# A change to a kernel

A Trainium2 kernel in Tile for eight cores. Each change is traced through the code before it is run; then its result is given, and at the end why.

## The inputs

From the reference program:

~~~python
kernel_name = 'mk_flamingo_gated_d1_seqx_r8_f7473f'
~~~

The reference program's inputs, by name, type and shape, before any split over the cores:

~~~text
x: bfloat16 [8, 256, 128]
ctx_512: bfloat16 [8, 64, 64]
g_xattn: bfloat16 [1]
g_ffn: bfloat16 [1]
L0_xattn_Wk: bfloat16 [128, 128]
L0_xattn_bk: bfloat16 [128]
L0_xattn_Wq: bfloat16 [128, 128]
L0_xattn_bq: bfloat16 [128]
L0_xattn_Wv: bfloat16 [128, 128]
L0_xattn_bv: bfloat16 [128]
L0_xattn_Wck: bfloat16 [64, 128]
L0_xattn_bck: bfloat16 [128]
L0_xattn_Wcq: bfloat16 [128, 128]
L0_xattn_bcq: bfloat16 [128]
L0_xattn_Wcv: bfloat16 [64, 128]
L0_xattn_bcv: bfloat16 [128]
L0_xattn_Wp: bfloat16 [128, 128]
L0_xattn_bp: bfloat16 [128]
L0_ffn_Wr: bfloat16 [128, 8]
L0_ffn_br: bfloat16 [8]
L0_ffn_ln_g: bfloat16 [128]
L0_ffn_ln_b: bfloat16 [128]
L0_ffn_W1: bfloat16 [8, 128, 512]
L0_ffn_b1: bfloat16 [8, 512]
L0_ffn_W2: bfloat16 [8, 512, 128]
L0_ffn_b2: bfloat16 [8, 128]
~~~

## The kernel

This version passes the check below. Lines that stand in the diff are not repeated here, as marked.

~~~python
# ... lines 1 to 16 stand in the diff
    var = (np.arange(128) // 8) % 4
    cf = np.zeros((128, 32), np.float32)
    for j in range(4):
        cf[:, j] = var == j
    cf[:, 4] = (var == 0) | (var == 1)
    cf[:, 5] = (var == 2) | (var == 3)
    cf[:, 6] = (var == 0) | (var == 2)
    cf[:, 7] = (var == 1) | (var == 3)
# ... lines 25 to 88 stand in the diff
        V.memset(zrow[:], 0.0)
        va = cp.tile([128, 2, 16, 9], F16, name="va")
        V.memset(va[:], 1.0)
        vcx = cp.tile([128, 4, 2, 2, 9], F16, name="vcx")
# ... lines 93 to 284 stand in the diff
            S.activation(ex[:], lg[:], AF.Exp, bias=nm[:, 0:1], accum_out=sm[:])
            gt = wk.tile([128, 2], F32, name="gt")
            V.reciprocal(gt[:, 0:1], sm[:])
# ... lines 288 to 338 stand in the diff
            with tc.collective(replica_groups=groups, shared_outs=[every[t][:]], sems=1) as cc:
# ... lines 340 to 345 stand in the diff
~~~

## The check

Each version is built for the chip and then run in the instruction-level simulator with its race detector on. The run must end, and the outputs must be finite and agree with the reference within bounds. A version can fail by a data race, a semaphore race, a deadlock, NaN or inf, wrong values, a read of memory that it has not written, or a refusal by the build. The simulator fills memory that was never written with NaN and refuses most reads of bytes that still belong to an earlier tile. Tile gives a tile its slot at its first write; tiles of one tag take their slots in the order in which the code first writes them, while other ready work may be reordered; a deadlock over slots is found when the kernel is built.

## Change 1, to the kernel above

~~~diff
--- before.py
+++ after.py
@@ -1,16 +1,18 @@
-import ml_dtypes
 import numpy as np
 from concourse import mybir
 F32, F16, B16 = mybir.dt.float32, mybir.dt.float16, mybir.dt.bfloat16
-AF, OP, AX = mybir.ActivationFunctionType, mybir.AluOpType, mybir.AxisListType
+AF, OP = mybir.ActivationFunctionType, mybir.AluOpType
 EPS = 1e-5
-SHIFT = 2.5
+EPS2 = EPS * EPS / (1.0 + EPS)
+CLN = float((1.0 + EPS) ** -0.5)
+SHIFT = 3.5
 SCALE = float(1.0 / np.sqrt(8.0))
-DVE_EXPERTS = (1, 3, 5, 7)
+DVE_EXPERTS = ((0, 1, 2, 4, 6), (0, 2, 4, 6))
 def input_shard_spec():
     s = ("core_a", "core_b", "hbm")
     return {"x": (s, None, None), "ctx_512": (s, None, None)}
 def kernel(tc, ins, outs):
+    from contextlib import ExitStack
     nc = tc.nc
     V, S, G, T = nc.vector, nc.scalar, nc.gpsimd, nc.tensor
     out = outs[0]
@@ -25,64 +27,55 @@
     cf[:, 8:16] = np.arange(8)[None]
     cf[:, 16] = -SHIFT
     cf[:, 17] = -0.5
+    cf[:, 18] = 0.5
+    c16 = np.zeros((128, 256), np.float16)
+    c16[:, 0:128] = np.eye(128)
+    c16[:, 128:256] = np.where(np.arange(128)[:, None] > np.arange(128)[None], -60000.0, 0.0)
     cf_d = nc.inline_tensor(cf, name="cf")
     id32_d = nc.inline_tensor(np.eye(128, dtype=np.float32), name="id32")
-    id16_d = nc.inline_tensor(np.eye(128, dtype=np.float16), name="id16")
-    idb_d = nc.inline_tensor(np.eye(128, dtype=ml_dtypes.bfloat16), name="idb")
+    c16_d = nc.inline_tensor(c16, name="c16")
     W = {k: ins["L0_xattn_" + k] for k in ("Wk", "Wq", "Wv", "Wck", "Wcq", "Wcv", "Wp")}
     bia = {k: ins["L0_xattn_" + k] for k in ("bk", "bq", "bv", "bck", "bcq", "bcv", "bp")}
     Fn = {k: ins["L0_ffn_" + k] for k in ("Wr", "br", "ln_g", "ln_b", "W1", "b1", "W2", "b2")}
-    from contextlib import ExitStack
     with ExitStack() as es:
         cp = es.enter_context(tc.sbuf_pool(name="const", bufs=1))
         wk = es.enter_context(tc.sbuf_pool(name="work", bufs=2))
-        pp = es.enter_context(tc.sbuf_pool(name="probs", bufs=20))
+        pp = es.enter_context(tc.sbuf_pool(name="probs", bufs=16))
         hp = es.enter_context(tc.sbuf_pool(name="hid", bufs=4))
         ps = es.enter_context(tc.psum_pool(name="ps", bufs=4))
-        pm = es.enter_context(tc.psum_pool(name="pm", bufs=1))
-        py = es.enter_context(tc.psum_pool(name="py", bufs=1))
-        pe = es.enter_context(tc.psum_pool(name="pe", bufs=1))
-        px = es.enter_context(tc.psum_pool(name="px", bufs=1))
+        pa = es.enter_context(tc.psum_pool(name="pa", bufs=1))
+        pe = es.enter_context(tc.psum_pool(name="pe", bufs=2))
+        es.enter_context(tc.manual_schedule())
         def load(eng, shape, dtype, src, name):
             t = cp.tile(shape, dtype, name=name)
             eng.dma_start(out=t[:], in_=src)
             return t
-        x_sb = load(nc.sync, [128, 2, 128], B16, ins["x"][0].rearrange("(t p) c -> p t c", p=128), "x_sb")
-        id16 = load(S, [128, 128], F16, id16_d[:, :], "id16")
-        wq = load(nc.sync, [128, 128], B16, W["Wq"][:, :], "wq")
+        SY = nc.sync
+        def powr(o, i, eps, col):
+            ve = wk.tile([128, 1], F32, name="ve")
+            G.tensor_scalar(ve[:], i, eps, None, OP.add)
+            G.tensor_tensor(o, ve[:], cst[:, col : col + 1], OP.pow)
+        rows = cp.tile([6, 128], B16, name="rows")
+        rb = cp.tile([1, 384], B16, name="rb")
+        def row(eng, i, n):
+            eng.dma_start(out=rows[i : i + 1, :], in_=n[:].unsqueeze(0))
+        x_sb = load(SY, [128, 2, 128], B16, ins["x"][0].rearrange("(t p) c -> p t c", p=128), "x_sb")
+        k16 = load(S, [128, 256], F16, c16_d[:, :], "k16")
+        row(G, 0, bia["bq"])
+        wkk = load(SY, [128, 128], B16, W["Wk"][:, :], "wk")
         cst = load(S, [128, 32], F32, cf_d[:, :], "cst")
-        rows = cp.tile([38, 128], B16, name="rows")
-        for i, (n, eng) in enumerate((("bq", G), ("bk", G), ("bcq", G), ("bck", G))):
-            eng.dma_start(out=rows[32 + i : 33 + i, :], in_=bia[n][:].unsqueeze(0))
-        S.dma_start(out=rows[0:32, :], in_=Fn["b1"][:, :].rearrange("e (c f) -> (e c) f", f=128))
-        for i, n in enumerate(("ln_g", "ln_b")):
-            S.dma_start(out=rows[36 + i : 37 + i, :], in_=Fn[n][:].unsqueeze(0))
-        idb = load(nc.sync, [128, 128], B16, idb_d[:, :], "idb")
-        wkk = load(nc.sync, [128, 128], B16, W["Wk"][:, :], "wk")
+        row(G, 1, bia["bk"])
+        wq = load(SY, [128, 128], B16, W["Wq"][:, :], "wq")
+        row(G, 2, bia["bcq"])
         ctx = load(S, [64, 64], B16, ins["ctx_512"][0], "ctx")
-        wv = load(nc.sync, [128, 128], B16, W["Wv"][:, :], "wv")
-        wcq = load(nc.sync, [128, 128], B16, W["Wcq"][:, :], "wcq")
-        wck = load(G, [64, 128], B16, W["Wck"][:, :], "wck")
-        wcv = load(G, [64, 128], B16, W["Wcv"][:, :], "wcv")
-        rb = cp.tile([1, 384], B16, name="rb")
-        G.dma_start(out=rb[:, 0:128], in_=bia["bv"][:].unsqueeze(0))
-        G.dma_start(out=rb[:, 128:256], in_=bia["bcv"][:].unsqueeze(0))
-        wp = load(nc.sync, [128, 128], B16, W["Wp"][:, :], "wp")
-        G.dma_start(out=rb[:, 256:384], in_=bia["bp"][:].unsqueeze(0))
-        gg = cp.tile([128, 2], B16, name="gg")
-        G.dma_start(out=gg[:, 0:1], in_=ins["g_xattn"][:].unsqueeze(0).to_broadcast([128, 1]))
-        G.dma_start(out=gg[:, 1:2], in_=ins["g_ffn"][:].unsqueeze(0).to_broadcast([128, 1]))
-        id32 = load(nc.sync, [128, 128], F32, id32_d[:, :], "id32")
-        w1 = cp.tile([128, 8, 512], B16, name="w1")
-        w2 = cp.tile([128, 8, 4, 128], B16, name="w2")
-        for a in range(0, 8, 4):
-            nc.sync.dma_start(out=w1[:, a : a + 4, :], in_=Fn["W1"][a : a + 4].rearrange("e d f -> d e f"))
-            nc.sync.dma_start(
-                out=w2[:, a : a + 4, :, :], in_=Fn["W2"][a : a + 4].rearrange("e (c f) d -> f e c d", f=128)
-            )
-        wr = load(G, [128, 8], B16, Fn["Wr"][:, :], "wr")
-        brb = load(G, [128, 8], B16, Fn["br"][:].unsqueeze(0).to_broadcast([128, 8]), "brb")
-        b2r = load(G, [1, 1024], B16, Fn["b2"][:, :].rearrange("e d -> (e d)").unsqueeze(0), "b2r")
+        wcq = load(SY, [128, 128], B16, W["Wcq"][:, :], "wcq")
+        wck = load(S, [64, 128], B16, W["Wck"][:, :], "wck")
+        row(G, 3, bia["bck"])
+        row(S, 4, Fn["ln_g"])
+        row(SY, 5, Fn["ln_b"])
+        wv = load(SY, [128, 128], B16, W["Wv"][:, :], "wv")
+        wcv = load(S, [64, 128], B16, W["Wcv"][:, :], "wcv")
+        id16, mneg = k16[:, 0:128], k16[:, 128:256]
         ones = cp.tile([1, 128], F16, name="ones")
         V.memset(ones[:], 1.0)
         zrow = cp.tile([1, 288], F16, name="zrow")
@@ -93,192 +86,190 @@
         V.memset(vcx[:], 0.0)
         V.memset(vcx[0:64, :, :, 0, 8:9], 1.0)
         V.memset(vcx[64:128, :, :, 1, 8:9], 1.0)
-        th = cp.tile([128, 2], F32, name="th")
-        S.activation(th[:], gg[:], AF.Tanh)
-        wr32 = cp.tile([128, 8], F32, name="wr32")
-        G.tensor_copy(wr32[:], wr[:])
-        bpt = cp.tile([1, 128], F16, name="bpt")
-        V.tensor_scalar(bpt[:], rb[:, 256:384], th[0:1, 0:1], None, OP.mult)
-        rowsT_ps = pm.tile([128, 38], B16, name="rowsT_ps", tag="m")
-        T.transpose(rowsT_ps[:], rows[:], idb[0:38, 0:38])
-        rowsT = cp.tile([128, 38], F32, name="rowsT")
-        V.tensor_copy(rowsT[:], rowsT_ps[:])
-        nb16 = cp.tile([128, 32], F16, name="nb16")
-        V.tensor_scalar(nb16[:], rowsT[:, 0:32], -1.0, None, OP.mult)
-        pb16 = cp.tile([128, 32], F16, name="pb16")
-        V.tensor_copy(pb16[:], rowsT[:, 0:32])
-        bqm = cp.tile([128, 4], F32, name="bqm")
-        V.tensor_scalar(bqm[:], cst[:, 0:4], rowsT[:, 32:33], None, OP.mult)
-        bcm = cp.tile([128, 4], F32, name="bcm")
-        V.tensor_scalar(bcm[:, 0:2], cst[:, 4:6], rowsT[:, 34:35], None, OP.mult)
-        V.tensor_scalar(bcm[:, 2:4], cst[:, 6:8], rowsT[:, 35:36], None, OP.mult)
+        warm = cp.tile([1, 2], F32, name="warm")
+        S.activation(warm[:, 0:1], ones[:, 0:1], AF.Exp)
         st = cp.tile([128, 2, 6], F32, name="st")
-        mv = cp.tile([128, 2, 2], F32, name="mv")
-        rs = cp.tile([128, 2], F32, name="rs")
-        ve = cp.tile([128, 2], F32, name="ve")
+        mv = [cp.tile([128, 2], F32, name=f"mv{t}") for t in range(2)]
+        rs = [cp.tile([128, 1], F32, name=f"rs{t}") for t in range(2)]
+        xn = [cp.tile([128, 128], F16, name=f"xn{t}") for t in range(2)]
+        xnT = cp.tile([128, 256], F16, name="xnT")
         for t in range(2):
             V.bn_stats(st[:, t, :], x_sb[:, t, :])
-            V.bn_aggr(mv[:, t, :], st[:, t, :])
-        V.tensor_scalar(ve[:], mv[:, :, 1], EPS, None, OP.add)
-        G.tensor_tensor(rs[:], ve[:], cst[:, 17:18].to_broadcast([128, 2]), OP.pow)
-        xn = cp.tile([128, 2, 128], F16, name="xn")
-        xt_ps = pm.tile([128, 256], F16, name="xt_ps", tag="m")
-        for t in range(2):
-            V.tensor_scalar(xn[:, t, :], x_sb[:, t, :], mv[:, t, 0:1], rs[:, t : t + 1], OP.subtract, OP.mult)
-            T.transpose(xt_ps[:, t * 128 : t * 128 + 128], xn[:, t, :], id16[:])
-        xnT = cp.tile([128, 256], F16, name="xnT")
-        V.tensor_copy(xnT[:], xt_ps[:])
-        ctxT_ps = pm.tile([64, 64], B16, name="ctxT_ps", tag="m")
-        T.transpose(ctxT_ps[:], ctx[:], idb[0:64, 0:64])
+            V.bn_aggr(mv[t][:], st[:, t, :])
+            powr(rs[t][:], mv[t][:, 1:2], EPS, 17)
+        rT_ps = ps.tile([128, 6], F32, name="rT_ps", tag="s")
+        T.matmul(rT_ps[:], rows[:], id16[0:6, 0:6], start=True, stop=True)
+        rowsT = cp.tile([128, 6], F32, name="rowsT")
+        S.copy(rowsT[:], rT_ps[:])
+        cT_ps = ps.tile([64, 64], F32, name="cT_ps", tag="s")
+        T.matmul(cT_ps[:], ctx[:], id16[0:64, 0:64], start=True, stop=True)
         ctxT = cp.tile([64, 2, 64], B16, name="ctxT")
-        V.tensor_copy(ctxT[:], ctxT_ps[:].unsqueeze(1).to_broadcast([64, 2, 64]))
-        q_ps = ps.tile([128, 256], F32, name="q_ps", tag="s")
-        T.matmul(q_ps[:], wq[:], xnT[:], start=True, stop=True)
-        k_ps = ps.tile([128, 256], F32, name="k_ps", tag="s")
-        T.matmul(k_ps[:], wkk[:], xnT[:], start=True, stop=True)
+        S.copy(ctxT[:], cT_ps[:].unsqueeze(1).to_broadcast([64, 2, 64]))
+        xT_ps = [ps.tile([128, 128], F32, name=f"xT_ps{t}", tag="s") for t in range(2)]
+        for t in range(2):
+            V.tensor_scalar(xn[t][:], x_sb[:, t, :], mv[t][:, 0:1], rs[t][:], OP.subtract, OP.mult)
+            T.matmul(xT_ps[t][:], xn[t][:], id16, start=True, stop=True)
+            S.copy(xnT[:, t * 128 : t * 128 + 128], xT_ps[t][:])
+        G.dma_start(out=rb[:, 0:128], in_=bia["bv"][:].unsqueeze(0))
+        G.dma_start(out=rb[:, 128:256], in_=bia["bcv"][:].unsqueeze(0))
+        gg = cp.tile([128, 2], B16, name="gg")
+        G.dma_start(out=gg[:, 0:1], in_=ins["g_xattn"][:].unsqueeze(0).to_broadcast([128, 1]))
+        G.dma_start(out=rb[:, 256:384], in_=bia["bp"][:].unsqueeze(0))
+        G.dma_start(out=gg[:, 1:2], in_=ins["g_ffn"][:].unsqueeze(0).to_broadcast([128, 1]))
+        wr = load(G, [128, 8], B16, Fn["Wr"][:, :], "wr")
+        brb = load(G, [128, 8], B16, Fn["br"][:].unsqueeze(0).to_broadcast([128, 8]), "brb")
+        b1r = load(G, [8, 512], B16, Fn["b1"][:, :], "b1r")
+        b2r = load(G, [8, 128], B16, Fn["b2"][:, :], "b2r")
+        wp = load(SY, [128, 128], B16, W["Wp"][:, :], "wp")
+        id32 = load(SY, [128, 128], F32, id32_d[:, :], "id32")
+        w1 = cp.tile([128, 8, 512], B16, name="w1")
+        w2 = cp.tile([128, 8, 4, 128], B16, name="w2")
+        for a in range(0, 8, 4):
+            SY.dma_start(out=w1[:, a : a + 4, :], in_=Fn["W1"][a : a + 4].rearrange("e d f -> d e f"))
+            SY.dma_start(
+                out=w2[:, a : a + 4, :, :], in_=Fn["W2"][a : a + 4].rearrange("e (p c) d -> p e c d", c=4)
+            )
         qm = [cp.tile([128, 4, 128], F16, name=f"qm{t}") for t in range(2)]
         kT = cp.tile([128, 256], F16, name="kT")
-        S.activation(kT[:], k_ps[:], AF.Identity, bias=rowsT[:, 33:34])
-        for t in range(2):
-            for j in range(4):
-                src = q_ps[:, t * 128 : t * 128 + 128]
-                if j % 2 == 0:
-                    V.tensor_scalar(qm[t][:, j, :], src, cst[:, j : j + 1], bqm[:, j : j + 1], OP.mult, OP.add)
-                else:
-                    S.activation(qm[t][:, j, :], src, AF.Identity, bias=bqm[:, j : j + 1], scale=cst[:, j : j + 1])
-        kc_ps = ps.tile([128, 64], F32, name="kc_ps", tag="s")
-        T.matmul(kc_ps[:], wck[:], ctxT[:, 0, :], start=True, stop=True)
+        qcm = cp.tile([128, 2, 256], F16, name="qcm")
         kcm = cp.tile([128, 2, 64], F16, name="kcm")
-        for s in range(2):
-            V.tensor_scalar(kcm[:, s, :], kc_ps[:], cst[:, 6 + s : 7 + s], bcm[:, 2 + s : 3 + s], OP.mult, OP.add)
-        qc_ps = ps.tile([128, 256], F32, name="qc_ps", tag="s")
-        T.matmul(qc_ps[:], wcq[:], xnT[:], start=True, stop=True)
-        qcm = cp.tile([128, 2, 256], F16, name="qcm")
-        for s in range(2):
-            V.tensor_scalar(qcm[:, s, :], qc_ps[:], cst[:, 4 + s : 5 + s], bcm[:, s : s + 1], OP.mult, OP.add)
-        for kb in range(2):
+        def proj_qk(t):
+            c = slice(t * 128, t * 128 + 128)
+            k_ps = ps.tile([128, 128], F32, name="k_ps", tag="s")
+            T.matmul(k_ps[:], wkk[:], xnT[:, c], start=True, stop=True)
+            q_ps = ps.tile([128, 128], F32, name="q_ps", tag="s")
+            T.matmul(q_ps[:], wq[:], xnT[:, c], start=True, stop=True)
+            S.activation(kT[:, c], k_ps[:], AF.Identity, bias=rowsT[:, 1:2])
+            V.scalar_tensor_tensor(
+                qm[t][:], q_ps[:].unsqueeze(1).to_broadcast([128, 4, 128]), rowsT[:, 0:1],
+                cst[:, 0:4].unsqueeze(2).to_broadcast([128, 4, 128]), OP.add, OP.mult,
+            )
+        def proj_kc():
+            kc_ps = ps.tile([128, 64], F32, name="kc_ps", tag="s")
+            T.matmul(kc_ps[:], wck[:], ctxT[:, 0, :], start=True, stop=True)
+            V.scalar_tensor_tensor(
+                kcm[:], kc_ps[:].unsqueeze(1).to_broadcast([128, 2, 64]), rowsT[:, 3:4],
+                cst[:, 6:8].unsqueeze(2).to_broadcast([128, 2, 64]), OP.add, OP.mult,
+            )
+        def proj_qc():
+            qc_ps = ps.tile([128, 256], F32, name="qc_ps", tag="s")
+            T.matmul(qc_ps[:], wcq[:], xnT[:], start=True, stop=True)
+            V.scalar_tensor_tensor(
+                qcm[:], qc_ps[:].unsqueeze(1).to_broadcast([128, 2, 256]), rowsT[:, 2:3],
+                cst[:, 4:6].unsqueeze(2).to_broadcast([128, 2, 256]), OP.add, OP.mult,
+            )
+        def proj_v(kb):
             v_ps = ps.tile([128, 128], F32, name="v_ps", tag="s")
             T.matmul(v_ps[:], ones[:], rb[:, 0:128], start=True, stop=False)
             T.matmul(v_ps[:], xnT[:, kb * 128 : kb * 128 + 128], wv[:], start=False, stop=True)
             V.tensor_copy(va[:, kb, :, 0:8], v_ps[:].rearrange("p (h d) -> p h d", d=8))
-        vc_ps = ps.tile([128, 128], F32, name="vc_ps", tag="s")
-        T.matmul(vc_ps[:], ones[:], rb[:, 128:256], start=True, stop=False)
-        T.matmul(vc_ps[:], ctxT[:].rearrange("c a k -> c (a k)"), wcv[:], start=False, stop=True)
-        vcv = vc_ps[:].rearrange("p (ra s d) -> p ra s d", s=2, d=8)
-        for s in range(2):
-            pr = slice(64 * s, 64 * s + 64)
-            V.tensor_copy(vcx[pr, :, :, s, 0:8].rearrange("p r a d -> p (r a) d"), vcv[pr, :, s, :])
-        b2c = cp.tile([1, 1024], F16, name="b2c")
-        for hf in range(2):
-            c_ps = pe.tile([1, 512], F32, name="c_ps", tag="y")
-            T.matmul(c_ps[:], ones[:, 0:1], b2r[:, hf * 512 : hf * 512 + 512], start=True, stop=False, skip_group_check=True)
-            for e in range(4 * hf, 4 * hf + 4):
-                if e in DVE_EXPERTS:
-                    for c in range(4):
-                        col = (e % 4) * 128
-                        T.matmul(
-                            c_ps[:, col : col + 128], pb16[:, 4 * e + c : 4 * e + c + 1], w2[:, e, c, :],
-                            start=False, stop=False, skip_group_check=True,
-                        )
-            V.tensor_copy(b2c[:, hf * 512 : hf * 512 + 512], c_ps[:])
-        x2 = px.tile([128, 2, 128], F32, name="x2")
-        T.matmul(x2[:], idb[:], x_sb[:], start=True, stop=False, skip_group_check=True)
-        T.matmul(
-            x2[:], ones[:], bpt[:].unsqueeze(1).to_broadcast([1, 2, 128]), start=False, stop=False, skip_group_check=True
-        )
+        def proj_vc():
+            vc_ps = ps.tile([128, 128], F32, name="vc_ps", tag="s")
+            T.matmul(vc_ps[:], ones[:], rb[:, 128:256], start=True, stop=False)
+            T.matmul(vc_ps[:], ctxT[:].rearrange("c a k -> c (a k)"), wcv[:], start=False, stop=True)
+            vcv = vc_ps[:].rearrange("p (ra s d) -> p ra s d", s=2, d=8)
+            for s in range(2):
+                pr = slice(64 * s, 64 * s + 64)
+                V.tensor_copy(vcx[pr, :, :, s, 0:8].rearrange("p r a d -> p (r a) d"), vcv[pr, :, s, :])
         def probs(lhsT, rhs, diag):
             s_ps = ps.tile([128, 512], F32, name="s_ps", tag="s")
-            T.matmul(s_ps[:], lhsT, rhs, start=True, stop=True)
+            if diag:
+                T.matmul(
+                    s_ps[:], id16, mneg.unsqueeze(1).to_broadcast([128, 4, 128]), start=True, stop=False
+                )
+            T.matmul(s_ps[:], lhsT, rhs, start=not diag, stop=True)
             p = pp.tile([128, 512], F16, name="p", tag="p")
             S.activation(p[:], s_ps[:], AF.Exp, bias=cst[:, 16:17], scale=SCALE)
-            if diag:
-                pv = p[:].rearrange("p (h q) -> p h q", h=4)
-                G.affine_select(
-                    pv, pv, [[0, 4], [1, 128]], OP.is_ge, 0.0, base=0, channel_multiplier=-1
+            return p
+        def sp(t, kb, r):
+            return probs(
+                kT[32 * r : 32 * r + 32, kb * 128 : kb * 128 + 128],
+                qm[t][32 * r : 32 * r + 32, :, :].rearrange("p j q -> p (j q)"),
+                t == kb,
+            )
+        def cpr(r):
+            return probs(
+                kcm[32 * r : 32 * r + 32, :, :].rearrange("p a k -> p (a k)"),
+                qcm[32 * r : 32 * r + 32, :, :].rearrange("p a q -> p (a q)"),
+                False,
+            )
+        A = [pa.tile([128, 512], F32, name=f"A{t}") for t in range(2)]
+        Y = [a[:, 0:288].rearrange("p (h d) -> p h d", d=9) for a in A]
+        X2 = [a[:, 256:384] for a in A]
+        def yzero(t):
+            T.matmul(A[t][:, 0:288], ones[:], zrow[:], start=True, stop=False, skip_group_check=True)
+        def pv_self(t, kb, r, p):
+            for j in range(4):
+                T.matmul(
+                    Y[t][:, 4 * r + j, :], p[:, j * 128 : j * 128 + 128], va[:, kb, 4 * r + j, :],
+                    start=False, stop=False, skip_group_check=True,
                 )
-            return p
-        def self_probs(t, kb):
-            return [
-                probs(
-                    kT[32 * r : 32 * r + 32, kb * 128 : kb * 128 + 128],
-                    qm[t][32 * r : 32 * r + 32, :, :].rearrange("p j q -> p (j q)"),
-                    t == kb,
+        def pv_cross(t, r, p):
+            for a in range(2):
+                i = 16 + 4 * r + 2 * a
+                T.matmul(
+                    Y[t][:, i : i + 2, :], p[:, a * 256 + t * 128 : a * 256 + t * 128 + 128], vcx[:, r, a, :, :],
+                    start=False, stop=False, skip_group_check=True,
                 )
-                for r in range(4)
-            ]
-        def cross_probs():
-            return [
-                probs(
-                    kcm[32 * r : 32 * r + 32, :, :].rearrange("p a k -> p (a k)"),
-                    qcm[32 * r : 32 * r + 32, :, :].rearrange("p a q -> p (a q)"),
-                    False,
-                )
-                for r in range(4)
-            ]
-        def attend(t, selfp, crossp):
-            y = py.tile([128, 32, 9], F32, name="y_ps", tag="yy")
-            T.matmul(y[:].rearrange("p a b -> p (a b)"), ones[:], zrow[:], start=True, stop=False, skip_group_check=True)
-            for kb in range(t + 1):
-                for r in range(4):
-                    for j in range(4):
-                        T.matmul(
-                            y[:, 4 * r + j, :], selfp[kb][r][:, j * 128 : j * 128 + 128], va[:, kb, 4 * r + j, :],
-                            start=False, stop=False, skip_group_check=True,
-                        )
-            for r in range(4):
-                for a in range(2):
-                    i = 16 + 4 * r + 2 * a
-                    T.matmul(
-                        y[:, i : i + 2, :], crossp[r][:, a * 256 + t * 128 : a * 256 + t * 128 + 128], vcx[:, r, a, :, :],
-                        start=False, stop=False, skip_group_check=True,
-                    )
+        def ynorm(t):
             rz = wk.tile([128, 32], F32, name="rz")
-            V.reciprocal(rz[:], y[:, :, 8])
+            V.reciprocal(rz[:], Y[t][:, :, 8])
             yn = wk.tile([128, 2, 128], F16, name="yn")
             V.tensor_tensor(
-                yn[:].rearrange("p s (h d) -> p (s h) d", d=8), y[:, :, 0:8],
+                yn[:].rearrange("p s (h d) -> p (s h) d", d=8), Y[t][:, :, 0:8],
                 rz[:].unsqueeze(2).to_broadcast([128, 32, 8]), OP.mult,
             )
-            yT_ps = pm.tile([128, 128], F32, name="yT_ps", tag="m")
-            T.matmul(yT_ps[:], yn[:, 0, :], id16[:], start=True, stop=False)
-            T.matmul(yT_ps[:], yn[:, 1, :], id16[:], start=False, stop=True)
+            return yn
+        def after(m, first):
+            tc.add_manual_dep(
+                m.ins, first.ins.name,
+                mybir.DependencyInfo(mybir.DependencyClass.NoSync, mybir.DependencyReason.DATA), reason="bank clear",
+            )
+        def ytrans(t, yn):
+            first = T.matmul(A[t][:, 0:128], yn[:, 0, :], id16, start=True, stop=False, skip_group_check=True)
+            T.matmul(A[t][:, 0:128], yn[:, 1, :], id16, start=False, stop=False, skip_group_check=True)
+            for lhsT, rhs in ((id16, x_sb[:, t, :]), (ones[:], bpt[:])):
+                m = T.matmul(X2[t], lhsT, rhs, start=False, stop=False, skip_group_check=True)
+                after(m, first)
             yT = wk.tile([128, 128], F16, name="yT")
-            V.tensor_scalar(yT[:], yT_ps[:], th[:, 0:1], None, OP.mult)
-            T.matmul(x2[:, t, :], yT[:], wp[:], start=False, stop=False, skip_group_check=True)
-        def normed(t):
+            V.tensor_scalar(yT[:], A[t][:, 0:128], th[:, 0:1], None, OP.mult)
+            return yT
+        def yproj(t, yT):
+            T.matmul(X2[t], yT[:], wp[:], start=False, stop=False, skip_group_check=True)
+        def norm_a(t):
             s6 = wk.tile([128, 6], F32, name="s6")
             m2 = wk.tile([128, 2], F32, name="m2")
-            V.bn_stats(s6[:], x2[:, t, :])
+            V.bn_stats(s6[:], X2[t])
             V.bn_aggr(m2[:], s6[:])
-            vv = wk.tile([128, 2], F32, name="vv")
-            V.tensor_scalar(vv[:, 0:1], m2[:, 1:2], 1.0 + EPS, EPS * EPS, OP.mult, OP.add)
             r2 = wk.tile([128, 1], F32, name="r2")
-            G.tensor_tensor(r2[:], vv[:, 0:1], cst[:, 17:18], OP.pow)
-            V.tensor_scalar(vv[:, 1:2], m2[:, 1:2], EPS, None, OP.add)
-            r1 = wk.tile([128, 1], F32, name="r1")
-            G.tensor_tensor(r1[:], vv[:, 1:2], cst[:, 17:18], OP.pow)
+            powr(r2[:], m2[:, 1:2], EPS2, 17)
+            r1 = wk.tile([128, 2], F32, name="r1")
+            powr(r1[:, 0:1], m2[:, 1:2], EPS, 17)
+            powr(r1[:, 1:2], m2[:, 1:2], EPS2, 18)
+            rho = wk.tile([128, 1], F32, name="rho")
+            G.tensor_tensor(rho[:], r1[:, 0:1], r1[:, 1:2], OP.mult)
             z = wk.tile([128, 128], F32, name="z")
-            V.tensor_scalar(z[:], x2[:, t, :], m2[:, 0:1], r2[:], OP.subtract, OP.mult)
-            zT_ps = pm.tile([128, 128], F32, name="zT_ps", tag="m")
-            T.transpose(zT_ps[:], z[:], id32[:])
+            V.tensor_scalar(z[:], X2[t], m2[:, 0:1], r2[:], OP.subtract, OP.mult)
+            return z, rho
+        def norm_b(t, z):
+            zT_ps = A[t][:, 128:256]
+            T.matmul(zT_ps, z[:], id32[:], start=False, stop=False, skip_group_check=True)
             hT = wk.tile([128, 128], F16, name="hT")
-            V.tensor_scalar(hT[:], zT_ps[:], rowsT[:, 36:37], rowsT[:, 37:38], OP.mult, OP.add)
+            V.tensor_scalar(hT[:], zT_ps, lng[:], rowsT[:, 5:6], OP.mult, OP.add)
             zT = wk.tile([128, 128], F32, name="zT")
-            S.copy(zT[:], zT_ps[:])
-            rho = wk.tile([128, 1], F32, name="rho")
-            V.scalar_tensor_tensor(rho[:], r1[:], vv[:, 0:1], r2[:], OP.mult, OP.mult)
-            return hT, zT, rho
-        def route(zT, rho):
-            lg_ps = pm.tile([128, 8], F32, name="lg_ps", tag="m")
-            T.matmul(lg_ps[:], zT[:], wr32[:], start=True, stop=True)
+            V.tensor_copy(zT[:], zT_ps)
+            return hT, zT
+        def route(t, zT, rho):
+            lg_ps = A[t][:, 384:392]
+            T.matmul(lg_ps, zT[:], wr32[:], start=False, stop=False, skip_group_check=True)
             lg = wk.tile([128, 8], F32, name="lg")
-            V.scalar_tensor_tensor(lg[:], lg_ps[:], rho[:], brb[:], OP.mult, OP.add)
+            V.scalar_tensor_tensor(lg[:], lg_ps, rho[:], brb[:], OP.mult, OP.add)
             mx = wk.tile([128, 8], F32, name="mx")
             ix = wk.tile([128, 8], mybir.dt.uint32, name="ix")
             V.max(mx[:], lg[:])
-            V.max_index(ix[:], mx[:], lg[:])
             nm = wk.tile([128, 2], F32, name="nm")
             V.tensor_scalar(nm[:, 0:1], mx[:, 0:1], -1.0, None, OP.mult)
+            V.max_index(ix[:], mx[:], lg[:])
             V.tensor_copy(nm[:, 1:2], ix[:, 0:1])
             ex = wk.tile([128, 8], F32, name="ex")
             sm = wk.tile([128, 1], F32, name="sm")
@@ -288,51 +279,171 @@
             V.tensor_scalar(gt[:, 1:2], gt[:, 0:1], th[:, 1:2], None, OP.mult)
             gm = wk.tile([128, 8], F32, name="gm")
             V.tensor_scalar(gm[:], cst[:, 8:16], nm[:, 1:2], gt[:, 1:2], OP.is_equal, OP.mult)
-            return gm
-        def moe(t, hT, gm):
-            for hf in range(2):
-                ye = pe.tile([128, 4, 128], F32, name="ye", tag="y")
+            gm16 = wk.tile([128, 8], F16, name="gm16")
+            G.tensor_copy(gm16[:], gm[:])
+            return gm, gm16
+        def bias2(t, gm16):
+            gT_ps = ps.tile([8, 128], F32, name="gT_ps", tag="s")
+            T.matmul(gT_ps[:], gm16[:], id16, start=True, stop=True)
+            gmT = wk.tile([8, 128], F16, name="gmT")
+            V.tensor_copy(gmT[:], gT_ps[:])
+            T.matmul(X2[t], gmT[:], b2c[:, t, :], start=False, stop=False, skip_group_check=True)
+        def up(t, e, hT):
+            u = ps.tile([128, 4, 128], F32, name="u", tag="s")
+            for c in range(4):
+                T.matmul(u[:, c, :], w1[:, e, c:512:4], hT[:], start=True, stop=True)
+            h = hp.tile([128, 4, 128], F16, name="h", tag="h")
+            if e in DVE_EXPERTS[t]:
+                V.tensor_tensor(h[:], u[:], nb16[:, :, e].unsqueeze(2).to_broadcast([128, 4, 128]), OP.max)
+            else:
+                for c in range(4):
+                    S.activation(h[:, c, :], u[:, c, :], AF.Relu, bias=b1T[:, c, e : e + 1])
+            return h
+        def down(e, h, ye):
+            for c in range(4):
                 T.matmul(
-                    ye[:].rearrange("p a b -> p (a b)"), ones[:], b2c[:, hf * 512 : hf * 512 + 512],
-                    start=True, stop=False, skip_group_check=True,
+                    ye[:, e % 4, :], h[:, c, :], w2[:, e, c, :], start=c == 0, stop=c == 3, skip_group_check=True
                 )
-                for e in range(4 * hf, 4 * hf + 4):
-                    u = ps.tile([128, 4, 128], F32, name="u", tag="s")
-                    for c in range(4):
-                        T.matmul(u[:, c, :], w1[:, e, c * 128 : c * 128 + 128], hT[:], start=True, stop=True)
-                    h = hp.tile([128, 4, 128], F16, name="h", tag="h")
-                    if e in DVE_EXPERTS:
-                        V.tensor_tensor(
-                            h[:], u[:], nb16[:, 4 * e : 4 * e + 4].unsqueeze(2).to_broadcast([128, 4, 128]), OP.max
+        def gate(t, hf, ye, gm):
+            ym = wk.tile([128, 4, 128], F16, name="ym")
+            V.tensor_tensor(
+                ym[:], ye[:], gm[:, 4 * hf : 4 * hf + 4].unsqueeze(2).to_broadcast([128, 4, 128]), OP.mult
+            )
+            for e in range(4):
+                T.matmul(X2[t], id16, ym[:, e, :], start=False, stop=False, skip_group_check=True)
+        def newye():
+            return pe.tile([128, 4, 128], F32, name="ye", tag="y")
+        def fin(t):
+            ot = cp.tile([128, 128], B16, name=f"ot{t}")
+            S.copy(ot[:], X2[t])
+            return ot
+        proj_qk(0)
+        P0 = [sp(0, 0, 0)]
+        proj_qk(1)
+        P0.append(sp(0, 0, 1))
+        proj_kc()
+        proj_qc()
+        P0.append(sp(0, 0, 2))
+        proj_v(0)
+        P0.append(sp(0, 0, 3))
+        PC = [cpr(0)]
+        proj_vc()
+        PC.append(cpr(1))
+        PC.append(cpr(2))
+        th = cp.tile([128, 2], F32, name="th")
+        S.activation(th[:], gg[:], AF.Tanh)
+        bpt = cp.tile([1, 128], F16, name="bpt")
+        V.tensor_scalar(bpt[:], rb[:, 256:384], th[0:1, 0:1], None, OP.mult)
+        yzero(0)
+        yzero(1)
+        for r in range(4):
+            pv_self(0, 0, r, P0[r])
+        PC.append(cpr(3))
+        proj_v(1)
+        wr32 = cp.tile([128, 8], F32, name="wr32")
+        G.tensor_copy(wr32[:], wr[:])
+        lng = cp.tile([128, 1], F32, name="lng")
+        G.tensor_scalar(lng[:], rowsT[:, 4:5], CLN, None, OP.mult)
+        P10 = [sp(1, 0, 0)]
+        for r in range(4):
+            pv_cross(0, r, PC[r])
+        P10.append(sp(1, 0, 1))
+        yn0 = ynorm(0)
+        P10.append(sp(1, 0, 2))
+        b1_ps = ps.tile([128, 4, 8], F32, name="b1_ps", tag="s")
+        for c in range(4):
+            T.matmul(b1_ps[:, c, :], b1r[:, c:512:4], id16[0:8, 0:8], start=True, stop=True)
+        yT0 = ytrans(0, yn0)
+        b1T = cp.tile([128, 4, 8], F32, name="b1T")
+        V.tensor_copy(b1T[:], b1_ps[:])
+        nb16 = cp.tile([128, 4, 8], F16, name="nb16")
+        G.tensor_scalar(nb16[:], b1T[:], -1.0, None, OP.mult)
+        pb16 = cp.tile([128, 4, 8], F16, name="pb16")
+        G.tensor_copy(pb16[:], b1T[:])
+        P10.append(sp(1, 0, 3))
+        yproj(0, yT0)
+        z0, rho0 = norm_a(0)
+        P11 = [sp(1, 1, 0)]
+        P11.append(sp(1, 1, 1))
+        hT0, zT0 = norm_b(0, z0)
+        P11.append(sp(1, 1, 2))
+        H = {}
+        H[0] = up(0, 0, hT0)
+        P11.append(sp(1, 1, 3))
+        gm0 = route(0, zT0, rho0)
+        H[1] = up(0, 1, hT0)
+        for r in range(4):
+            pv_self(1, 0, r, P10[r])
+            pv_self(1, 1, r, P11[r])
+            pv_cross(1, r, PC[r])
+        H[2] = up(0, 2, hT0)
+        yn1 = ynorm(1)
+        ye = newye()
+        down(0, H[0], ye)
+        yT1 = ytrans(1, yn1)
+        H[3] = up(0, 3, hT0)
+        down(1, H[1], ye)
+        yproj(1, yT1)
+        z1, rho1 = norm_a(1)
+        H[4] = up(0, 4, hT0)
+        down(2, H[2], ye)
+        hT1, zT1 = norm_b(1, z1)
+        down(3, H[3], ye)
+        H[5] = up(0, 5, hT0)
+        gate(0, 0, ye, gm0[0])
+        ye = newye()
+        gm1 = route(1, zT1, rho1)
+        H[6] = up(0, 6, hT0)
+        down(4, H[4], ye)
+        H[7] = up(0, 7, hT0)
+        down(5, H[5], ye)
+        c_ps = pe.tile([128, 2, 8], F32, name="c_ps", tag="y")
+        for t in range(2):
+            for e in range(8):
+                for c in range(4):
+                    if e in DVE_EXPERTS[t]:
+                        T.matmul(
+                            c_ps[:, t, e : e + 1], w2[:, e, c, :], pb16[:, c, e : e + 1],
+                            start=c == 0, stop=c == 3, skip_group_check=True,
                         )
-                    else:
-                        for c in range(4):
-                            S.activation(h[:, c, :], u[:, c, :], AF.Relu, bias=rowsT[:, 4 * e + c : 4 * e + c + 1])
-                    for c in range(4):
-                        T.matmul(
-                            ye[:, e % 4, :], h[:, c, :], w2[:, e, c, :], start=False, stop=False, skip_group_check=True
-                        )
-                ym = wk.tile([128, 4, 128], F16, name="ym")
-                V.tensor_tensor(
-                    ym[:], ye[:], gm[:, 4 * hf : 4 * hf + 4].unsqueeze(2).to_broadcast([128, 4, 128]), OP.mult
-                )
-                for e in range(4):
-                    T.matmul(x2[:, t, :], id16[:], ym[:, e, :], start=False, stop=False, skip_group_check=True)
-            ot = cp.tile([128, 128], B16, name=f"ot{t}")
-            S.copy(ot[:], x2[:, t, :])
-            return ot
-        s00 = self_probs(0, 0)
-        cr = cross_probs()
-        attend(0, [s00], cr)
-        s10 = self_probs(1, 0)
-        s11 = self_probs(1, 1)
-        n0 = normed(0)
-        g0 = route(*n0[1:])
-        attend(1, [s10, s11], cr)
-        o0 = moe(0, n0[0], g0)
-        n1 = normed(1)
-        g1 = route(*n1[1:])
-        o1 = moe(1, n1[0], g1)
+        cT = cp.tile([128, 2, 8], F16, name="cT")
+        G.memset(cT[:], 0.0)
+        for t in range(2):
+            for e in DVE_EXPERTS[t]:
+                pass
+            ev = [e for e in DVE_EXPERTS[t]]
+        for t in range(2):
+            n = len(DVE_EXPERTS[t])
+            if DVE_EXPERTS[t] == tuple(range(DVE_EXPERTS[t][0], DVE_EXPERTS[t][0] + n)):
+                sl = slice(DVE_EXPERTS[t][0], DVE_EXPERTS[t][0] + n)
+                V.tensor_copy(cT[:, t, sl], c_ps[:, t, sl])
+            else:
+                V.tensor_copy(cT[:, t, 0:8:2], c_ps[:, t, 0:8:2])
+                for e in DVE_EXPERTS[t]:
+                    if e % 2:
+                        V.tensor_copy(cT[:, t, e : e + 1], c_ps[:, t, e : e + 1])
+        b2_ps = pe.tile([8, 2, 128], F32, name="b2_ps", tag="y")
+        for t in range(2):
+            T.matmul(b2_ps[:, t, :], cT[:, t, :], id16, start=True, stop=False, skip_group_check=True)
+            T.matmul(b2_ps[:, t, :], id16[0:8, 0:8], b2r[:], start=False, stop=True, skip_group_check=True)
+        b2c = cp.tile([8, 2, 128], F16, name="b2c")
+        V.tensor_copy(b2c[:], b2_ps[:])
+        bias2(0, gm0[1])
+        down(6, H[6], ye)
+        H[8] = up(1, 0, hT1)
+        down(7, H[7], ye)
+        H[9] = up(1, 1, hT1)
+        gate(0, 1, ye, gm0[0])
+        o0 = fin(0)
+        bias2(1, gm1[1])
+        for hf in range(2):
+            ye = newye()
+            for e in range(4 * hf, 4 * hf + 4):
+                if e + 2 < 8:
+                    H[10 + e] = up(1, e + 2, hT1)
+                down(e, H[8 + e], ye)
+            gate(1, hf, ye, gm1[0])
+        o1 = fin(1)
         every = [cp.tile([128, 8, 128], B16, name=f"every{t}") for t in range(2)]
         groups = [list(range(8))]
         for t, o in enumerate((o0, o1)):
@@ -340,6 +451,6 @@
                 (recv,) = cc.sems
                 inc = cc.remote_dma_broadcast_einops(every[t][:], o[:], remote_sem=recv, repeat="R p f -> S p R f")
                 cc.wait_inc(recv, inc, acquire=[every[t][:]])
-            nc.sync.dma_start(
+            SY.dma_start(
                 out=out[:, t * 128 : t * 128 + 128, :].rearrange("r p c -> p r c"), in_=every[t][:]
             )
~~~

### Trace

**Step 1. Hunks in order.**
- Header: `AX` and `ml_dtypes` go; `EPS2`, `CLN`, `SHIFT = 3.5` and per-token-tile `DVE_EXPERTS` arrive.
- Constants and pools: `cst` column 18; `c16` (identity plus mask); `probs` 20 to 16; PSUM pools `ps` 4, `pa` (A0, A1), `pe` 2; `manual_schedule`.
- Loads: `rows` [6,128], `k16`, `b1r`, `b2r`, W2 as `(p c)`.
- Layer norm: `powr` on GpSimd, transposes by matmul against `id16`.
- Projections: fused `scalar_tensor_tensor`; mask by matmul.
- Attention: Y, X2, zT and logits share bank `A[t]`.
- Experts: strided W1, hidden pool `h`, `c_ps`, `cT`, `b2_ps`, `bias2`; a hand-written order; the final collective is almost unchanged.

**Step 2. Names.** `idb`, `pm`, `py`, `px` and `AX` have no remaining use in the printed new code. `powr` reads `cst`, which is loaded before the first `powr` call. `bpt`, `th`, `lng`, `wr32`, `b1T`, `nb16` and `b2c` are closures; `bpt`/`th` precede `ytrans(0)`, `lng` precedes `norm_b`, `nb16`/`b1T` precede `up(0,0)`, and `b2c` precedes `bias2(0)`. All six rows are DMAed before `rT_ps`.

**Step 3. PSUM space.** 4 tiles of `s`, A0 and A1 at 512 × 4 = 2048 bytes, 2 of `y`: exactly 8 banks.

**Step 4. Does sharing bank A lose partial sums?** `yzero` starts the bank and Y accumulates in 0:288. `ytrans` issues `A[t][:, 0:128]` with `start=True`. The Trainium skill's PSUM page says that this clears written-bits over the whole 2 KiB bank, not the data. That matmul needs `yn`, which VectorE writes after reading Y, so Y is dead by then. X2 at 256:384 then finds clear bits: `id16, x_sb` overwrites, and bias, projection, bias2 and gate add. The region 128:256 still has clear bits, so zT overwrites stale Y. Columns 384:392 do the same for logits. No later `start=True` reaches A. Had an X2 matmul run before the clear, its sum would be lost; `after(m, first)` plus PE program order is aimed at that, and matmuls complete in order.

**Step 5. Bank collisions.** VectorE reads `A[t][:,0:128]` while PE could write X2 in the same bank. Both belong to one tile, and Tile serializes two engines on one bank within a tensor. `yproj` additionally needs `yT`. No unordered pair remains.

**Step 6. Row tiles in one bank.** With `diag`, the mask matmul has K=128 and the score matmul K=32 at row group r, into one `s_ps`. Can they overlap in the array? The K=128 one occupies every row group, so they are not disjoint row tiles. K=1 and K=8 writes into A likewise share row group 0 with the K=128 ones.

**Step 7. Mask value.** `c16[p,128+q]` is -60000 for p > q; `id16.T @ mneg` keeps [key, query]. fp16 holds -60000 exactly (1875 × 32). Scaled it is about -21213, and exp gives 0. Every query keeps its own key, so the denominator is positive. `SHIFT` cancels in the ratio. The operand shapes are [128,512] out against [128,4,128] moving, 512 elements each; no printed line shows that pairing accepted by the builder, so this stays a small risk.

**Step 8. Projection algebra.** Old: q·m + m·b. New: (q + b)·m with `rowsT[:,0:1]`=bq, 1=bk, 2=bcq, 3=bck. Masks are `cst[0:4]`, `[4:6]`, `[6:8]`. Each STT has one PSUM input.

**Step 9. Norm algebra.** Old r2 = (v(1+E)+E²)^-½ = CLN·(v+EPS2)^-½. The new z omits CLN, and `lng` = ln_g·CLN restores it. The logit factor: z·rho = (x-m)(v+EPS2)^-½ · (v+EPS)^-½ · (v+EPS2)^½ = (x-m)(v+EPS)^-½, as before. Three `ve` tiles over two slots are all used by GpSimd in order. GpSimd touches only SBUF here: mv, m2, rowsT, b1T, gm are SBUF tiles.

**Step 10. Expert layout.** Hidden index is f = 4p + c on all sides: `w1[:, e, c:512:4]`, `b1r[:, c:512:4]` and W2 `(p c)`. For c = 3 the slice runs 3, 7, …, 511: 128 elements.

**Step 11. Bias correction.** max(u,-b1) = relu(u+b1) - b1, so b1·W2 must be added for DVE experts. `c_ps[:,t,e]` does four matmuls, closed before the next start clears the bits; earlier data stays. For t=0 the copies take 0,2,4,6 and then 1; for t=1 0,2,4,6. Unwritten odd columns are never read, and `cT` is zeroed first. `b2_ps` is cT.T plus b2; `bias2` multiplies by the gate, matching the old gate on ye.

**Step 12. Slots of `y`.** Order: ye1, ye2 (down 4, 5), c_ps, b2_ps, then ye2 again (down 6, 7). c_ps takes ye1's slot after `gate(0,0)`. Does b2_ps need ye2's slot, whose release lies after `bias2(0)`? A strict ring would hang there. Slots come from a free pool, and c_ps is released by the `cT` copies, which precede b2_ps. It takes that slot; ye2 stays put.

**Step 13. Other slots.** probs: 4 P0 + 4 PC + 4 P10 + 4 P11 = 16, no reuse needed. `h`: H4 follows down(0); at H7 the live ones are H5, H6, H7; at H10 H8, H9, H10. `s`: b1_ps is held only across `ytrans`, with no other `s` tile between. `hT`, `gm`, `gm16`, `rho`: two values, two slots.

**Step 14. `pv` inputs.** `va[:,1]` is filled by `proj_v(1)` before `pv_self(1,1)`; its ones column comes from the memset. PC[3] is made before `pv_cross(0,3)`.

**Step 15. Weighing.** No traced place gives a fault. The riskiest new access is X2, zT and logits accumulating in the bank that held Y; it is closed by the single `start=True` in `ytrans` after `yn`, with `after(m, first)`. Remaining doubt lies in builder acceptance (2-D against 3-D matmul, manual schedule, the `y` slots). The forecast is that the version passes.

Verdict before the run: it passes the check (chance of passing: 77 in 100).

### Result

The version was refused by the build.

~~~text
ValueError: add_manual_dep: a NoSync edge I-346 (traced at kernel.py:269) -> I-344 (traced at kernel.py:266) (reason: bank clear) is not allowed inside a manual_schedule() region
~~~

## Trying a fix

The message refuses a NoSync edge from I-346 (line 269) to I-344 (line 266), reason `bank clear`, inside a `manual_schedule()` region. The change enters that region before the loads and never leaves it early. In `ytrans`, counted from the lines, I-344 is `first`, the matmul with `start=True`; the second `yn` matmul follows, and I-346 is the first X2 matmul `m`. `after(m, first)` asks for the refused edge at the first call, `ytrans(0, yn0)`. The repair must keep the clear before both X2 matmuls without an edge. The code already writes it first; all are TensorE instructions, and a manual schedule should keep that order. So `after` goes and the hand-written order stays. Its only call is in this loop, which also serves `ytrans(1, yn1)`.

~~~diff
--- before.py
+++ after.py
@@ -221,15 +221,9 @@
             )
             return yn
-        def after(m, first):
-            tc.add_manual_dep(
-                m.ins, first.ins.name,
-                mybir.DependencyInfo(mybir.DependencyClass.NoSync, mybir.DependencyReason.DATA), reason="bank clear",
-            )
         def ytrans(t, yn):
-            first = T.matmul(A[t][:, 0:128], yn[:, 0, :], id16, start=True, stop=False, skip_group_check=True)
+            T.matmul(A[t][:, 0:128], yn[:, 0, :], id16, start=True, stop=False, skip_group_check=True)
             T.matmul(A[t][:, 0:128], yn[:, 1, :], id16, start=False, stop=False, skip_group_check=True)
             for lhsT, rhs in ((id16, x_sb[:, t, :]), (ones[:], bpt[:])):
-                m = T.matmul(X2[t], lhsT, rhs, start=False, stop=False, skip_group_check=True)
-                after(m, first)
+                T.matmul(X2[t], lhsT, rhs, start=False, stop=False, skip_group_check=True)
             yT = wk.tile([128, 128], F16, name="yT")
             V.tensor_scalar(yT[:], A[t][:, 0:128], th[:, 0:1], None, OP.mult)
~~~

No manual edge remains in the printed code, and TensorE should receive the clearing matmul before both X2 matmuls, so their sums survive. No tile, byte or slot is added. The build had already traced the masked score matmuls, which removes the doubt of step 7. Still open are the two `y` slots around `c_ps` and `b2_ps`, and the collective inside the manual region; either could show a hidden fault. Passing is likely. Chance of passing: 80 in 100.

The patched version passed the check.

The run confirms that the build accepts `ytrans` without the edge and that the outputs agree; the patched version was not run on a chip. The patch cures the fault for the check. It gives up the explicit statement that the clear comes first, which now rests on written order, but no overlap or other part of the change. The two open risks of the forecast, the `y` slots and the collective in the region, did not show.

## Why change 1 failed

The rule that decides the case comes from the message alone: a bare `manual_schedule()` region, as here, accepts no NoSync `add_manual_dep` edge between two of its instructions. Before the change there was neither a region nor an edge. `x2` had its own bank, opened by its first matmul, and `yT_ps` another, so the `start=True` of the `y` transposes cleared nothing that X2 needed. The Trainium skill's PSUM page says that matmuls complete in program order, which suffices once the region keeps the written order.

On a chip. The build refuses this version, so no program exists and nothing reaches a chip.

The trace in hindsight. Step 4's account of the written-bits and of the matmul order stands, but it named `after(m, first)` beside PE program order and asked whether the order holds, not whether the call is accepted where it stands. Step 1 had listed `manual_schedule`, yet no step set it against `add_manual_dep`. The printed code shows both, with `DependencyClass.NoSync` between two instructions of one engine. That made the call redundant in a hand-ordered region and a builder call to be doubted; the prohibition itself is printed nowhere before the message.

Step 15 repeated the omission by naming that call as a closing line, said wrongly that no traced place gives a fault, and put its builder doubt only loosely on "manual schedule". Step 12's reasoning on the free pool for `y` agrees with the run: the patched version keeps those lines and passes.

To carry over. When a change enters `manual_schedule()`, check every explicit scheduling call inside the region, here `add_manual_dep` with a NoSync edge, for whether the builder accepts it there. Between matmuls on TensorE inside such a region, the written order already carries the order that such an edge would state.
